# A change to a kernel

A Trainium2 kernel in raw Bass. Each change is traced through the code before it is run; then its result is given, and at the end why.

## The inputs

The reference program's inputs, by name, type and shape:

~~~text
x: float32 [4, 512, 512]
ctx_1024: float32 [4, 512, 256]
L0_xattn_Wq: float32 [512, 512]
L0_xattn_bq: float32 [512]
L0_xattn_Wk: float32 [256, 512]
L0_xattn_bk: float32 [512]
L0_xattn_Wv: float32 [256, 512]
L0_xattn_bv: float32 [512]
L0_xattn_Wkv_dca: float32 [256, 1024]
L0_xattn_bkv_dca: float32 [1024]
L0_xattn_qn_w: float32 [32]
L0_xattn_qn_b: float32 [32]
L0_xattn_kn_w: float32 [32]
L0_xattn_kn_b: float32 [32]
L0_xattn_kn_dca_w: float32 [32]
L0_xattn_kn_dca_b: float32 [32]
L0_xattn_Wo: float32 [512, 512]
L0_xattn_bo: float32 [512]
L0_ffn_Wr: float32 [512, 7]
L0_ffn_br: float32 [7]
L0_ffn_gate_bias: float32 [7]
L0_ffn_Wup: float32 [7, 512, 512]
L0_ffn_bup: float32 [7, 512]
L0_ffn_Wgate: float32 [7, 512, 512]
L0_ffn_bgate: float32 [7, 512]
L0_ffn_Wdown: float32 [7, 512, 512]
L0_ffn_bdown: float32 [7, 512]
L0_ffn_Wsu: float32 [512, 512]
L0_ffn_bsu: float32 [512]
L0_ffn_Wsg: float32 [512, 512]
L0_ffn_bsg: float32 [512]
L0_ffn_Wsd: float32 [512, 512]
L0_ffn_bsd: float32 [512]
~~~

## The kernel

This version passes the check below. Parts that the changes do not touch are left out, as marked.

~~~python
from contextlib import ExitStack
import numpy as np
import concourse.bass as bass
from concourse import mybir
F32 = mybir.dt.float32
F16 = mybir.dt.float16
BF16 = mybir.dt.bfloat16
I32 = mybir.dt.int32
U32 = mybir.dt.uint32
ALU = mybir.AluOpType
ACT = mybir.ActivationFunctionType
AX = mybir.AxisListType
ds = bass.ds
P = 128
B = 4
S = 512
D = 512
C = 256
H = 16
HD = D // H
NDCA = 16
NMAIN = S - NDCA
TB = S // P
NT = B * TB
KD = D // P
KC = C // P
CH = D // P
E = 7
NM = 3
TOP = 2
NBLK = (B * S * TOP + E * (P - 1)) // P
NSLOT = NBLK * P
NFIRST = 8
NBASE = 4
WS = 16.0
QS = 32.0
LN_EPS = 1e-5
HEAD_EPS = 1e-6
VSEG = 5
PAIR = 2
# ... lines 41 to 47 stand in the diff
        return
    eng.wait_ge(sem, value)
class Map:
    def __init__(self, nc, base, limit):
        self.nc, self.at, self.limit = nc, base, limit
    def __call__(self, name, shape, dt):
        size = int(np.prod(shape[1:])) * (2 if dt in (F16, BF16) else 4)
        t = self.nc.alloc_sbuf_tensor_at(name, shape, dt, offset=self.at)
        self.at += -(-size // 32) * 32
        assert self.at <= self.limit, (name, self.at, self.limit)
        return t
def build(nc, t, out, upto=99, dbg=None):
    ctx = ExitStack()
    mine = []
    def sem(name):
        mine.append(nc.alloc_semaphore(name=name))
        return mine[-1]
# ... lines 65 to 70 left out
    with ctx:
        q_dram = dram("q_dram", (3, B * D, S), F16)
        k_dram = dram("k_dram", (3, B * D, S), F16)
# ... lines 74 to 78 left out
        PER_E = W_BYTES // E
# ... lines 80 to 85 left out
        O_BYTES = B * KD * 2 * S * 2
# ... lines 87 to 89 left out
        ident_b = const("ident_b", [P, P], BF16)
        ones = const("ones", [P, 2, HD], F32)
# ... lines 92 to 103 left out
        bias = nc.alloc_sbuf_tensor_at("bias", [P, 2, D], F32, offset=AUX_AT)
        WO_AT = SBUF_HI - CONST - 2 * KD * D * 2
        wo = nc.alloc_sbuf_tensor_at("wo", [P, 2, KD, D], F16, offset=WO_AT)
        V_AT = (WO_AT - V_BYTES) // 32 * 32
        v_all = nc.alloc_sbuf_tensor_at("v_all", [P, VSEG, B * H, HD], F32, offset=V_AT)
        O_AT = V_AT - O_BYTES
        oT_all = nc.alloc_sbuf_tensor_at("oT_all", [P, B, KD, 2, S], F16, offset=O_AT)
        zero = nc.alloc_sbuf_tensor_at("zero", [P, D], F32, offset=O_AT + (B - 1) * KD * 2 * S * 2)
        half_sb = Map(nc, SBUF_LO, V_AT)
        q_st = half_sb("q_st", [P, 2, 2, CH, PAIR * P], F16)
        k_st = half_sb("k_st", [P, 2, 2, CH, PAIR * P], F16)
        HALVES_AT = half_sb.at
        STK_AT = SBUF_LO + E_EARLY * PER_E
# ... lines 117 to 123 stand in the diff
        qk_stored = [[sem(f"{x}_stored{k}") for k in range(2)] for x in "qk"]
# ... lines 125 to 130 stand in the diff
        mine.clear()
        def load_half(eng, raw, loaded, k, half, m):
            shared = isinstance(k, int) and k in (0, E + 1)
            src = s_dram[m][:, ds(half * 2, 2), :] if shared else w_dram[m][:, ds((k - 1) * KD + half * 2, 2), :]
            eng.dma_start(raw, src).then_inc(loaded, 16)
        def split_half(pool, raw, loaded, arrived, k, half, m, n, piece):
            x = (k % E if isinstance(k, int) else k) * 2 + half
            hi, lo = (w_exp[:, ds(x, 1), m, y, :, :].rearrange("p o k n -> p (o k n)") for y in range(2))
            w = raw.rearrange("p k n -> p (k n)")
            ws = ws_tile[:, :].broadcast_to([P, KD // 2 * D])
            if piece == 0:
                pool.wait_ge(loaded, 16 * arrived)
                pool.tensor_tensor(hi, w, ws, ALU.mult).then_inc(w_scaled, 1)
            elif piece == 1:
                pool.wait_ge(w_scaled, 2 * n + 1)
                pool.tensor_tensor(seen[:, :], ws_tile[:, :], ws_tile[:, :], ALU.add)
                pool.tensor_scalar(w, w, WS, 0.0, ALU.mult, ALU.add).then_inc(w_scaled, 1)
            else:
                pool.wait_ge(w_scaled, 2 * n + 2)
                pool.tensor_tensor(lo, w, hi, ALU.subtract).then_inc(split_done, 1)
        def scale_half(act, raw, loaded, arrived, k, half, m, n, piece):
            hi = w_exp[:, k % E * 2 + half, m, 0, :, :]
            if piece == 0:
                act.wait_ge(loaded, 16 * arrived)
                act.activation(hi, raw, ACT.Copy, scale=WS).then_inc(w_scaled, 1)
            else:
                act.wait_ge(w_scaled, 2 * n + 1)
                act.activation(raw, raw, ACT.Copy, scale=WS).then_inc(w_scaled, 1)
# ... lines 159 to 170 left out
def project(nc, t, sem, g_):
    ident, ident_b, ones, v_all, m_main, m_dca, wo = (
        g_[k] for k in ("ident", "ident_b", "ones", "v_all", "m_main", "m_dca", "wo"))
    q_dram, k_dram = g_["q_dram"], g_["k_dram"]
    sb = Map(nc, g_["HALVES_AT"], g_["V_AT"])
# ... lines 176 to 181 left out
    sb = Map(nc, g_["STK_AT"] + 2 * SLOTS * S * 2, g_["V_AT"])
# ... lines 183 to 217 left out
    s = {n: sem("p_" + n) for n in names.split()}
# ... lines 219 to 221 left out
    with ExitStack() as ps:
        def bank(name):
            return ps.enter_context(nc.psum_tensor(name, [P, 512], F32))
        psX, psC, psQ, psK, psV, psQT, psKT = (bank("p_" + n) for n in ("psX", "psC", "psQ", "psK", "psV", "psQT", "psKT"))
# ... lines 226 to 239 left out
        def store(sp, b, j):
# ... lines 241 to 244 left out
            for buf, dst, hi, lo, done in ((q_st, q_dram, "q_h", "q_l", st_q), (k_st, k_dram, "k_h", "k_l", st_k)):
                sp.wait_ge(s[hi], g + 1)
                sp.wait_ge(s[lo], g + 1)
                for r, part in enumerate((0, 0, 1) if dst is q_dram else (0, 1, 0)):
                    d = dst[r, ds(b * D, D), slot * PAIR * P:(slot + 1) * PAIR * P]
                    sp.dma_start(d.rearrange("(c p) t -> p c t", p=P), buf[:, slot, part]).then_inc(done[slot], 16)
        def later(b, j, n):
            return (b, j + n) if j + n < TB else (b + 1, j + n - TB)
        def earlier(b, j, n):
            return (b, j - n) if j >= n else (b - 1, j - n + TB)
        def w_view(w, natural):
            return w.rearrange("p (h two d) -> p h two d" if natural else "p (two h d) -> p h two d", two=2, d=HD)
        def k_cols(w):
            return w_view(w, True)[:, :, 0, :]
        def v_cols(w):
            return w_view(w, True)[:, :, 1, :]
        def v_view(b, seg):
            return v_all[:, seg, ds(b * H, H), :]
# ... lines 263 to 268 stand in the diff
        @block.sync
        def _(sp):
            def rows(name):
                return t[name].rearrange("(k p) n -> p k n", p=P)
            load(sp, 0, 0)
            sp.dma_start(wq_raw[:, :, :], rows("L0_xattn_Wq")).then_inc(s["wq_ld"], 16)
            load(sp, 0, 1)
            sp.dma_start(wkv_raw[:, :, 0:D], rows("L0_xattn_Wk")).then_inc(s["wkv_ld"], 16)
            sp.dma_start(wkv_raw[:, :, D:2 * D], rows("L0_xattn_Wv")).then_inc(s["wkv_ld"], 16)
            sp.dma_start(wdca_raw[:, :, :], rows("L0_xattn_Wkv_dca")).then_inc(s["wdca_ld"], 16)
            load(sp, 0, 2)
            sp.dma_start(wo_raw[:, :, :], rows("L0_xattn_Wo")).then_inc(s["wo_ld"], 16)
            def steps(b, last):
                for j in range(TB):
                    if not (last and j >= TB - 3):
                        load(sp, b, j + 3)
                    if j % PAIR and not (isinstance(b, int) and b == 0 and j == 1):
# ... lines 286 to 293 left out
        def _(pool):
# ... lines 295 to 305 left out
            pool.memset(ones[:, 0, HD // 2:HD], 0.0).then_inc(s["masks"], 1)
            pool.memset(cTm[:, :, :, :], 0.0).then_inc(s["masks"], 1)
            pool.memset(cTd[:, :, :, :], 0.0).then_inc(s["masks"], 1)
            for n, (src, dst) in enumerate(((wkv_raw, wkv), (wdca_raw, wdca))):
                for c in range(KC):
                    pool.wait_ge(s["w_hi"], KC * n + c + 2)
                    pool.tensor_tensor(w_view(dst[:, 1, c, :], False), w_view(src[:, c, :], n == 0), w_view(dst[:, 0, c, :], False),
                                       ALU.subtract).then_inc(s["w_lo"], 1)
            def mid(b, j):
                g = g_of(b, j)
                pool.wait_ge(s["hr_r"], g + 1)
                for n, (src, dst, dn, free) in enumerate(((qf, qn, "qn_r", "qT_t"), (kf, kn, "kn_r", "kT_t"))):
                    at_least(pool, s[free], g)
                    r = hr[:, j % 2, n * H:(n + 1) * H].unsqueeze(2).broadcast_to([P, H, HD])
                    pool.tensor_tensor(dst[:, :].rearrange("p (h d) -> p h d", d=HD),
                                       src[:, j % 2].rearrange("p (h d) -> p h d", d=HD), r, ALU.mult).then_inc(s[dn], 1)
            def back(b, j):
                g = g_of(b, j)
                for buf, src, hi, dn in ((q_st, qa, "q_h", "q_l"), (k_st, ka, "k_h", "k_l")):
                    pool.wait_ge(s[hi], g + 1)
                    c = (j % PAIR) * P
                    pool.tensor_tensor(buf[:, j // PAIR, 1, :, c:c + P], src[:, :, :],
                                       buf[:, j // PAIR, 0, :, c:c + P], ALU.subtract).then_inc(s[dn], 1)
# ... lines 329 to 335 left out
            pool.tensor_tensor(wo[:, 1].rearrange("p k n -> p (k n)"), wo_raw[:, :, :].rearrange("p k n -> p (k n)"),
                               wo[:, 0].rearrange("p k n -> p (k n)"), ALU.subtract).then_inc(s["wo_lo"], 1)
# ... lines 338 to 342 left out
        def _(act):
# ... lines 344 to 348 left out
            for v, n in ((0, P), (1, P - NDCA)):
                for half, name in ((0, "L0_xattn_bk"), (1, "L0_xattn_bv")):
                    act.dma_start(bkv[0:n, v, half * D:(half + 1) * D], t[name].partition_broadcast(n)).then_inc(s["b_loaded"], 16)
# ... lines 352 to 358 left out
            def front(b, j):
# ... lines 360 to 362 left out
                act.activation(xT[:, j % 2, 0], psX[:, :].rearrange("p (k n) -> p k n", n=P), ACT.Copy).then_inc(s["xT_h"], 1)
                act.wait_ge(s["cT_t"], g + 1)
                pc = psC[:, 0:C].rearrange("p (k n) -> p k n", n=P)
                if j < TB - 1:
                    at_least(act, s["v_mm"], g - 1)
                    act.activation(cT[:, j % 2, 0], pc, ACT.Copy).then_inc(s["cT_h"], 1)
                else:
# ... lines 370 to 372 left out
                    act.activation(cTd[:, 0, :, m:P], pc[:, :, m:P], ACT.Copy).then_inc(s["cT_h"], 1)
# ... lines 374 to 382 left out
            def back(b, j):
# ... lines 384 to 386 left out
                for buf, a, p_t, tt, dn, hi, lo, stored, w in (
# ... lines 388 to 393 left out
                    ins = act.activation(a[:, :, 0:m], pt[:, :, 0:m], ACT.Identity,
                                         scale=affine_s[:, w:w + 1], bias=affine_s[:, w + 1:w + 2])
                    if m < P:
                        ins = act.activation(a[:, :, m:P], pt[:, :, m:P], ACT.Identity,
                                             scale=affine_s[:, 4:5], bias=affine_s[:, 5:6])
# ... lines 399 to 437 left out
        def _(dve):
            sums = [0]
# ... lines 440 to 481 left out
            def mid(b, j):
# ... lines 483 to 489 left out
                dve.scalar_tensor_tensor(heads(kf[:, j % 2]), heads(psK[:, :]), 1.0 / WS, k_cols(bkv[:, var, :]), ALU.mult, ALU.add).then_inc(s["k_ev"], 1)
                dve.wait_ge(s["v_mm"], g + 1)
                v_out = heads(vf[:, :]) if var else v_view(b, j)
                dve.scalar_tensor_tensor(v_out, heads(psV[:, :]), 1.0 / WS, v_cols(bkv[:, var, :]), ALU.mult, ALU.add).then_inc(s["v_ev"], 1)
# ... lines 494 to 498 left out
                dve.tensor_reduce(hv[:, j % 2], sq[:, :, :].rearrange("p n (h d) -> p (n h) d", d=HD), AX.X, ALU.add).then_inc(s["hv_s"], 1)
                dve.wait_ge(s["hv_s"], g + 1)
                dve.tensor_scalar(hv[:, j % 2], hv[:, j % 2], 1.0 / HD, HEAD_EPS, ALU.mult, ALU.add).then_inc(s["hv_r"], 1)
            def mid_b(b, j):
# ... lines 503 to 505 left out
                dve.reciprocal(hr[:, j % 2], hs_[:, j % 2]).then_inc(s["hr_r"], 1)
# ... lines 507 to 521 left out
            for c in range(KD):
                dve.tensor_reduce(wsum[:, c, :], heads(wq_raw[:, c, :]), AX.X, ALU.add).then_inc(s["w_sum"], 1)
            sums[0] = KD
            dve.wait_ge(s["w_sum"], KD)
            for c in range(KD):
                ins = dve.scalar_tensor_tensor(heads(wq_raw[:, c, :]), wsum[:, c, :].unsqueeze(2).broadcast_to([P, H, HD]), -1.0 / HD,
                                               heads(wq_raw[:, c, :]), ALU.mult, ALU.add)
            ins.then_inc(s["w_cent"], 1)
            dve.wait_ge(s["w_hi"], 1)
            dve.scalar_tensor_tensor(wq[:, 1].rearrange("p k n -> p (k n)"), wq_raw[:, :, :].rearrange("p k n -> p (k n)"),
                                     WS, wq[:, 0].rearrange("p k n -> p (k n)"), ALU.mult, ALU.subtract).then_inc(s["wq_lo"], 1)
# ... lines 533 to 549 left out
        def _(pe):
            pe.wait_ge(s["masks"], 1)
            def front(b, j):
# ... lines 553 to 555 left out
                for c in range(KD):
                    ins = pe.transpose(psX[:, c * P:(c + 1) * P], xn[:, j % 2, c * P:(c + 1) * P], ident[:, :])
                ins.then_inc(s["xT_t"], 1)
                pe.wait_ge(c_ld[j % 2], 16 * (b * (TB // 2) + j // 2 + 1))
                at_least(pe, s["cT_l"], g)
                for c in range(KC):
                    ins = pe.transpose(psC[:, c * P:(c + 1) * P], c_in[:, j % 2, c * P:(c + 1) * P], ident[:, :])
                ins.then_inc(s["cT_t"], 1)
            def product(dst, terms):
                for n, (a, w) in enumerate(terms):
                    ins = pe.matmul(dst, a, w, start=(n == 0), stop=(n == len(terms) - 1))
# ... lines 567 to 569 left out
            def mid(b, j):
# ... lines 571 to 574 left out
                product(psQ[:, :], passes(xT[:, j % 2], wq, slice(0, D), KD)).then_inc(s["q_mm"], 1)
# ... lines 576 to 584 left out
            def back(b, j):
                g = g_of(b, j)
                for src, dst, rdy, used, dn in ((qn, psQT, "qn_r", "qa_r", "qT_t"), (kn, psKT, "kn_r", "ka_r", "kT_t")):
# ... lines 588 to 591 left out
                    for c in range(CH):
                        ins = pe.transpose(dst[:, c * P:(c + 1) * P], src[:, c * P:(c + 1) * P], ident[:, :])
                    ins.then_inc(s[dn], 1)
            def steps(b, first, last):
                for j in range(TB):
                    nxt = (b, j + 1) if j < TB - 1 else (b + 1, 0)
                    if not (last and j == TB - 1):
                        front(*nxt)
                    mid(b, j)
                    if j:
                        back(b, j - 1)
                    elif not first:
                        back(b - 1, TB - 1)
            front(0, 0)
            pe.wait_ge(s["a_loaded"], 16 * 6)
            pe.transpose(psKT[:, 0:6], affine[:, :], ident[0:6, 0:6]).then_inc(s["aff_t"], 1)
            steps(0, True, False)
            with pe.Fori(1, B - 1) as b:
                steps(b, False, False)
            steps(B - 1, False, True)
# ... lines 612 to 662 stand in the diff
            for buf, dst, done, parts in ((g_["q_st"], q_dram, g_["qk_stored"][0], (0, 0, 1)), (g_["k_st"], k_dram, g_["qk_stored"][1], (0, 1, 0))):
                for r, part in enumerate(parts):
                    d = dst[r, (B - 1) * D:B * D, pair * PAIR * P:(pair + 1) * PAIR * P]
                    sp.dma_start(d.rearrange("(c p) t -> p c t", p=P), buf[:, pair, part]).then_inc(done[pair], 16)
            for u in range(N):
                if u == 2 * G - 1:
                    for q in g_["qk_stored"][0] + g_["qk_stored"][1]:
                        sp.wait_ge(q, 3 * 16 * NT // PAIR // 2)
# ... lines 671 to 688 stand in the diff
            pool.wait_ge(s["sel"], 1)
            pool.memset(g_["ws_tile"][:, :], WS).then_inc(g_["split_done"], 1)
            pool.wait_ge(g_["split_done"], 1)
            sel = k_stk[K3:KR, :, :]
            pool.affine_select(out=sel, in_=sel, compare_op=ALU.is_ge, fill=0.0, base=NMAIN - 1,
                               pattern=[[0, SLOTS], [-1, S]], channel_multiplier=1000).then_inc(s["sel"], 1)
            pool.wait_ge(s["sel"], 2)
            pool.affine_select(out=sel, in_=sel, compare_op=ALU.is_ge, fill=0.0, base=1000 - NMAIN,
# ... lines 697 to 820 stand in the diff
                at_least(pe, s["exp"], TB * w + k - 1)
                pe.matmul(psT[:, k % 2], k_stk[0:KR, w % SLOTS, k * P:(k + 1) * P], q_stk[0:KR, w % SLOTS, :],
                          start=True, stop=True).then_inc(s["t_mm"], 1)
            def four(dst, stationary, gr, moving, first, last):
                for j in range(G):
# ... lines 826 to 870 stand in the diff
    low = Map(nc, SBUF_LO + E_EARLY * g_["PER_E"], g_["O_AT"])
    xn2 = low("xn2", [P, NT, D], F32)
    XT_AT = low.at
    xT_all = low("xT_all", [P, B, KD, 2, S], F16)
    nT = low("nT", [P, KD, P], F32)
    logits = low("logits", [P, NT, E], F32)
    R = [P, NT, E]
    br = low("br", [P, E], F32)
    gb = low("gb", [P, E], F32)
    tri = low("tri", [P, P], F32)
    ones = low("ones_r", [P, P], F32)
    ramp_i = low("ramp_i", [P, E], I32)
    ramp = low("ramp", [P, E], F32)
    bidx_i = low("bidx_i", [P, NBLK], I32)
    bidx = low("bidx", [P, NBLK], F32)
    lg, bg, eq, cand, prod, member, within, tile_n, scan_a, scan_b, place = (
        low("r_" + n, R, F32) for n in "lg bg eq cand prod member within tile_n scan_a scan_b place".split())
    oh = [low(f"oh{k}", R, F32) for k in range(TOP)]
    top = low("top", [P, NT], F32)
    sel = low("sel_l", [P, TOP, NT], F32)
# ... lines 891 to 910 left out
    sb = Map(nc, g_["V_AT"], g_["WO_AT"])
# ... lines 912 to 927 left out
    s = {n: sem("o_" + n) for n in names.split()}
# ... lines 929 to 939 left out
    with ExitStack() as ps:
        def bank(name):
            return ps.enter_context(nc.psum_tensor(name, [P, 512], F32))
# ... lines 943 to 953 left out
        def _(sp):
# ... lines 955 to 977 left out
            for b in range(B // 2, B):
                sp.wait_ge(s["xT_l"], TB * (b + 1))
                sp.dma_start(g_["xT_dram"][:, (b - B // 2) * KD * 2 * S:(b - B // 2 + 1) * KD * 2 * S],
                             xT_all[:, b, :, :, :].rearrange("p k x s -> p (k x s)")).then_inc(xT_st[b - B // 2], 16)
# ... lines 982 to 996 left out
            pool.tensor_tensor(x_in[:, 0], g_["a_raw"][:, 0, :], g_["a_raw"][:, 1, :], ALU.add).then_inc(s["xb_r"], 1)
# ... lines 998 to 1062 left out
        def _(dve):
# ... lines 1064 to 1086 left out
            def turned_low(n):
                dve.wait_ge(s["xT_h"], n + 1)
                at = slice(n % TB * P, (n % TB + 1) * P)
# ... lines 1090 to 1216 left out
        def _(pe):
            def turn(n):
# ... lines 1219 to 1221 left out
                for c in range(KD):
                    ins = pe.transpose(psN[n % 2][:, c * P:(c + 1) * P], xn2[:, n, c * P:(c + 1) * P], ident[:, :])
                ins.then_inc(s["nT_t"], 1)
            def attended(n):
# ... lines 1226 to 1228 left out
                for i, (q, x, y) in enumerate(terms):
                    ins = pe.matmul(psY[n % 2][:, :], oT_all[:, b, q, x, j * P:(j + 1) * P], wo[:, y, q, :],
                                    start=(i == 0), stop=(i == len(terms) - 1))
                ins.then_inc(s["y_mm"], 1)
            def scores(n):
                pe.wait_ge(s["nT_c"], n + 1)
                if n == 0:
                    pe.wait_ge(s["r_loaded"], 16)
                for q in range(KD):
                    ins = pe.matmul(psR[:, n * (E + 1):n * (E + 1) + E], nT[:, q, :], wr[:, q, :], start=(q == 0), stop=(q == KD - 1))
                ins.then_inc(s["r_mm"], 1)
# ... lines 1240 to 1252 left out
            def product(dst, terms):
                for i, (a, b) in enumerate(terms):
                    ins = pe.matmul(dst[:, :], a, b, start=(i == 0), stop=(i == len(terms) - 1))
                return ins
            def up(grp, c):
                free("u", grp, c)
                pe.wait_ge(s["xT_l"], TB * grp + TB)
                at = slice(c * P, (c + 1) * P)
                product(chunk_bank("u", grp, c), [(weight(0, y, q)[:, at], xT_all[:, grp, q, x, :]) for q in range(KD)
                                                  for x, y in ((0, 0), (1, 0), (0, 1))]).then_inc(s["u_mm"], 1)
            def gate(grp, c):
                free("g", grp, c)
                pe.wait_ge(s["u_l"], KD * grp + KD)
                at = slice(c * P, (c + 1) * P)
                product(chunk_bank("g", grp, c), [(weight(1, y, q)[:, at], uT[grp][:, q, x, :]) for q in range(KD)
                                                  for x, y in ((0, 0), (1, 0), (0, 1))]).then_inc(s["g_mm"], 1)
            def down(grp, j):
                free("d", grp, j)
                pe.wait_ge(s["g_l"], KD * grp + KD)
                at = slice(j * P, (j + 1) * P)
# ... lines 1273 to 1306 left out
def routed(nc, t, sem, g_):
    w_exp, blk_k, blk_w, ident, seen, ws_tile, bias = (
        g_[k] for k in "w_exp blk_k blk_w ident seen ws_tile bias".split())
    tag = "e_"
    N = NBLK
    sb = Map(nc, SBUF_LO + E * g_["PER_E"], g_["AUX_AT"])
# ... lines 1313 to 1319 left out
    raw = sb("e_raw", [P, 2, 2, D], F32)
# ... lines 1321 to 1323 left out
    raw_ld = [sem("e_raw_loaded0"), sem("e_raw_loaded1")]
# ... lines 1325 to 1341 left out
    with ExitStack() as ps:
        def bank(name):
            return ps.enter_context(nc.psum_tensor(tag + name, [P, 512], F32))
        psX, psU, psUT, psG, psGT, psY = (bank(n) for n in ("psX", "psU", "psUT", "psG", "psGT", "psY"))
# ... lines 1346 to 1402 left out
        def _(act):
            def hi_part(dst, src):
                return act.activation(dst, src[:, :].rearrange("p (k n) -> p k n", n=P), ACT.Copy)
# ... lines 1406 to 1459 left out
        def _(pe):
            def transposes(dst, src, done):
                for c in range(KD):
                    ins = pe.transpose(dst[:, c * P:(c + 1) * P], src[:, c * P:(c + 1) * P], ident[:, :])
                ins.then_inc(done, 1)
            def product(dst, a, w, m, chunks=range(KD)):
# ... lines 1466 to 1469 left out
                for k, (stationary, moving) in enumerate(terms):
                    ins = pe.matmul(dst[:, :], stationary, moving, start=(k == 0 and chunks[0] == 0),
# ... lines 1472 to 1509 left out
def late(nc, t, sem, g_, out):
    w_exp, slot, prob, pmat, ident, xT, of, b_up, b_gate = (
        g_[k] for k in "w_exp slot prob pmat ident xT_late of_first b_up b_gate".split())
    GRP = (NT - NFIRST) // TB
    K3 = 3 * (E + 1)
    low = Map(nc, SBUF_LO, SBUF_LO + g_["PER_E"])
    yr0 = low("l_yr0", [P, 6, TOP, D], F32)
    sb = Map(nc, g_["LATE_AT"], g_["WO_AT"] + 2 * KD * D * 2)
# ... lines 1518 to 1759 left out
~~~

## The check

Each version is built for the chip and then run in the instruction-level simulator with its race detector on. The run must end, and the outputs must be finite and agree with the reference within bounds. A version can fail by a data race, a semaphore race, a deadlock, NaN or inf, wrong values, a read of memory that it has not written, or a refusal by the build. The simulator fills memory that was never written with NaN and refuses most reads of bytes that still belong to an earlier tile.

## Change 1, to the kernel above

~~~diff
--- before.py
+++ after.py
@@ -41,7 +41,7 @@
 UNROLL = 4
 E_EARLY = 2
 HEAD_GROUP = 4
-SLOTS = HEAD_GROUP + 1
+SLOTS = HEAD_GROUP
 SBUF_LO, SBUF_HI = 16512, 229344
 def at_least(eng, sem, value):
     if isinstance(value, int) and value <= 0:
@@ -117,7 +117,11 @@
         stk_sb = Map(nc, STK_AT, STK_AT + 2 * SLOTS * S * 2)
         q_stk = stk_sb("q_stk", [P, SLOTS, S], F16)
         k_stk = stk_sb("k_stk", [P, SLOTS, S], F16)
-        a_raw = nc.alloc_sbuf_tensor_at("a_raw", [P, 2, D], F32, offset=stk_sb.at)
+        A_RAW_AT = stk_sb.at
+        a_raw = nc.alloc_sbuf_tensor_at("a_raw", [P, 2, D], F32, offset=A_RAW_AT)
+        late_heads = Map(nc, O_AT + (B - 1) * KD * 2 * S * 2 + 2 * S * 2, O_AT + O_BYTES)
+        q_hi = late_heads("q_hi", [P, 2, S], F16)
+        k_hi = late_heads("k_hi", [P, 2, S], F16)
         w_names = ("L0_ffn_Wup", "L0_ffn_Wgate", "L0_ffn_Wdown")
         s_dram = [t[n].rearrange("(k p) n -> p k n", p=P) for n in ("L0_ffn_Wsu", "L0_ffn_Wsg", "L0_ffn_Wsd")]
         w_dram = [t[n].rearrange("e (k p) n -> p (e k) n", p=P) for n in w_names]
@@ -125,6 +129,7 @@
         x0_loaded = sem("x0_loaded")
         bo_loaded = sem("bo_loaded")
         stk_loaded = [sem(f"stack_loaded{n}") for n in range(SLOTS)]
+        hi_loaded = [sem(f"hi_loaded{n}") for n in range(2)]
         xs_zeroed = sem("xs_zeroed")
         split_done = sem("w_split_done")
         w_scaled = sem("w_scaled")
@@ -263,6 +268,9 @@
         def first_heads(sp):
             for q in st_q + st_k:
                 sp.wait_ge(q, 3 * 16 * (B - 1))
+            for gr in range(2):
+                for stk, dr in ((g_["q_hi"], q_dram), (g_["k_hi"], k_dram)):
+                    sp.dma_start(stk[:, gr, :], dr[0, gr * P:(gr + 1) * P, :]).then_inc(g_["hi_loaded"][gr], 16)
             for u in range(SLOTS):
                 for stk, dr in ((g_["q_stk"], q_dram), (g_["k_stk"], k_dram)):
                     sp.dma_start(stk[0:3 * HD, u, :], dr[:, u * HD:(u + 1) * HD, :]).then_inc(g_["stk_loaded"][u], 16)
@@ -612,51 +620,44 @@
             back(B - 1, TB - 1)
 SCALE = float(HD) ** -0.5
 def attend(nc, t, sem, g_):
-    ident_b, ones, v_all, oT_all, q_stk, k_stk, zero, loaded = (
-        g_[k] for k in "ident_b ones v_all oT_all q_stk k_stk zero stk_loaded".split())
+    ident_b, ones, v_all, oT_all, q_stk, k_stk, q_hi, k_hi, zero, loaded, hi_loaded = (
+        g_[k] for k in "ident_b ones v_all oT_all q_stk k_stk q_hi k_hi zero stk_loaded hi_loaded".split())
     q_dram, k_dram = g_["q_dram"], g_["k_dram"]
     N = B * H
     G = HEAD_GROUP
-    LAG = G + 2
+    NG = N // G
     RING = (5, 5, 6, 7)
     SUMS = G + 1
     K3 = 3 * HD
     KR = K3 + 2
-    LAST = N + LAG + 4
+    PERIODS = NG + 3
     raw = g_["a_raw"]
-    sb = Map(nc, g_["STK_AT"] + 2 * SLOTS * S * 2 + 2 * D * 4, g_["O_AT"])
-    nm = sb("nm", [P, 2, TB, 2], BF16)
+    sb = Map(nc, g_["A_RAW_AT"] + 2 * D * 4, g_["O_AT"])
+    nm = sb("nm", [P, TB, G, HD], BF16)
     p_t = [sb(f"p_t{k}", [P, RING[k], S], F32) for k in range(TB)]
     p_sum = sb("p_sum", [P, SUMS, S], F32)
     d_rec = sb("d_rec", [P, S // HD, 2], F32)
     r_main = sb("r_main", [P, 2, S], F32)
     r_dca = sb("r_dca", [P, S], F32)
-    names = """sel max m_mm mrow s_mm t_mm exp sum_1 sum_2 sums_mm d_mm v_mm dca_mm d_seen d_rec rec_main rec_dca o_main o_dca o_sum o_hi o_lo"""
+    names = """sel nm0 max m_mm mrow s_mm t_mm exp sum_1 sums_mm d_mm v_mm dca_mm d_seen d_rec rec_main rec_dca o_main o_dca o_sum o_hi o_lo"""
     s = {n: sem("a_" + n) for n in names.split()}
     raw_ld = sem("a_raw_loaded")
     zeroed = sem("a_zeroed")
     CLEAR_AT = 2 * G
     with ExitStack() as ps:
-        psS = ps.enter_context(nc.psum_tensor("a_psS", [P, 2, 512], F32))
+        psS = ps.enter_context(nc.psum_tensor("a_psS", [P, G, 512], F32))
         psT = ps.enter_context(nc.psum_tensor("a_psT", [P, 2, 512], F32))
-        psM = ps.enter_context(nc.psum_tensor("a_psM", [P, 512], F32))
         psO = ps.enter_context(nc.psum_tensor("a_psO", [P, 512], F32))
-        psOd = ps.enter_context(nc.psum_tensor("a_psOd", [P, 512], F32))
-        psD = ps.enter_context(nc.psum_tensor("a_psD", [P, 512], F32))
+        psX = ps.enter_context(nc.psum_tensor("a_psX", [P, 512], F32))
         block = ps.enter_context(nc.Block())
-        def head(u):
-            return 0 <= u < N
-        def group(u, p):
-            v = u - LAG
-            return v // G, 2 * (v % G) + p
-        def there(gr):
-            return 0 <= gr < N // G
+        def scored(p):
+            return 0 <= p < NG
         def probs(n, k):
             return p_t[k][:, n % RING[k], :]
         early = [(m, k, half) for m in range(NM) for k in range(E_EARLY) for half in range(2)]
-        def early_at(u):
-            n, j = divmod(u - 2 * G, G)
-            return (n, j) if u >= 2 * G and n < len(early) else (None, j)
+        def early_of(p):
+            n = p - 2
+            return n if 0 <= n < len(early) else None
         @block.sync
         def _(sp):
             pair = TB // PAIR - 1
@@ -671,18 +672,23 @@
                 n = u - CLEAR_AT
                 if n == 0:
                     sp.wait_ge(zeroed, 1)
+                gr = u // G + 1
+                if u % G == 0 and 2 <= gr < NG:
+                    sp.wait_ge(s["s_mm"], TB * (gr - 1))
+                    for stk, dr in ((q_hi, q_dram), (k_hi, k_dram)):
+                        sp.dma_start(stk[:, gr % 2, :], dr[0, gr * P:(gr + 1) * P, :]).then_inc(hi_loaded[gr % 2], 16)
+                if u >= SLOTS:
+                    sp.wait_ge(s["t_mm"], TB * (u - SLOTS + 1))
+                    for stk, dr in ((q_stk, q_dram), (k_stk, k_dram)):
+                        sp.dma_start(stk[0:K3, u % SLOTS, :], dr[:, u * HD:(u + 1) * HD, :]).then_inc(loaded[u % SLOTS], 16)
                 if 0 <= n < NBLK:
                     sp.dma_start(g_["xs_dram"][n * P:(n + 1) * P, :], zero[:, :]).then_inc(g_["xs_zeroed"], 16)
-                if u < SLOTS:
-                    continue
-                at_least(sp, s["t_mm"], TB * (u - SLOTS + 1))
-                for stk, dr in ((q_stk, q_dram), (k_stk, k_dram)):
-                    sp.dma_start(stk[0:K3, u % SLOTS, :], dr[:, u * HD:(u + 1) * HD, :]).then_inc(loaded[u % SLOTS], 16)
             sp.wait_ge(g_["split_done"], len(early) + 1)
             sp.dma_start(raw[:, 0, :], t["x"].rearrange("b s d -> (b s) d")[0:P, :]).then_inc(g_["x0_loaded"], 16)
             sp.dma_start(raw[:, 1, :], t["L0_xattn_bo"].partition_broadcast(P)).then_inc(g_["bo_loaded"], 16)
         @block.gpsimd
         def _(pool):
+            pool.memset(nm[:, :, :, :], 0.0).then_inc(s["nm0"], 1)
             pool.memset(zero[:, :], 0.0).then_inc(zeroed, 1)
             pool.wait_ge(zeroed, 1)
             pool.memset(k_stk[K3:KR, :, :], QS).then_inc(s["sel"], 1)
@@ -697,124 +703,137 @@
                                pattern=[[0, SLOTS], [1, S]], channel_multiplier=-1000).then_inc(s["sel"], 1)
             def p_sums(w):
                 at_least(pool, s["sums_mm"], (w - SUMS) // G + 1)
-                t_ = p_sum[:, w % SUMS, :]
                 pool.wait_ge(s["exp"], TB * w + 2)
-                pool.tensor_tensor(t_, probs(w, 0), probs(w, 1), ALU.add).then_inc(s["sum_1"], 1)
-                pool.wait_ge(s["exp"], TB * w + 3)
-                pool.wait_ge(s["sum_1"], w + 1)
-                pool.tensor_tensor(t_, t_, probs(w, 2), ALU.add).then_inc(s["sum_2"], 1)
+                pool.tensor_tensor(p_sum[:, w % SUMS, :], probs(w, 0), probs(w, 1), ALU.add).then_inc(s["sum_1"], 1)
             def load(n):
                 m, k, half = early[n]
                 g_["load_half"](pool, raw[:, :, :], raw_ld, k, half, m)
+            def low(n, piece):
+                m, k, half = early[n]
+                g_["split_half"](pool, raw[:, :, :], raw_ld, n + 1, k, half, m, n, piece)
             load(0)
-            for u in range(LAST):
-                gr, h = group(u, 0)
-                if head(u - 2):
-                    p_sums(u - 2)
-                if there(gr - 1) and h == 2:
-                    pool.wait_ge(s["o_main"], gr)
-                    pool.wait_ge(s["o_dca"], gr)
-                    pool.tensor_tensor(r_main[:, (gr - 1) % 2], r_main[:, (gr - 1) % 2], r_dca[:, :], ALU.add).then_inc(s["o_sum"], 1)
-                if there(gr - 1) and h == 6:
-                    b, c = divmod(gr - 1, KD)
-                    pool.wait_ge(s["o_hi"], gr)
-                    pool.tensor_tensor(oT_all[:, b, c, 1, :], r_main[:, (gr - 1) % 2], oT_all[:, b, c, 0, :], ALU.subtract).then_inc(s["o_lo"], 1)
-                n, j = early_at(u)
-                if n is not None and j == 2:
-                    m, k, half = early[n]
-                    g_["split_half"](pool, raw[:, :, :], raw_ld, n + 1, k, half, m, n, 2)
-                    if n + 1 < len(early):
+            for p in range(PERIODS):
+                n = early_of(p)
+                for i in range(TB):
+                    if i == 0 and scored(p - 3):
+                        pool.wait_ge(s["o_main"], p - 2)
+                        pool.wait_ge(s["o_dca"], p - 2)
+                        pool.tensor_tensor(r_main[:, (p - 3) % 2], r_main[:, (p - 3) % 2], r_dca[:, :], ALU.add).then_inc(s["o_sum"], 1)
+                    if scored(p - 1):
+                        p_sums(G * (p - 1) + i)
+                    if i == 2 and scored(p - 3):
+                        b, c = divmod(p - 3, KD)
+                        pool.wait_ge(s["o_hi"], p - 2)
+                        pool.tensor_tensor(oT_all[:, b, c, 1, :], r_main[:, (p - 3) % 2], oT_all[:, b, c, 0, :], ALU.subtract).then_inc(s["o_lo"], 1)
+                    if n is not None and i in (1, 3):
+                        low(n, 1 if i == 1 else 2)
+                    if n is not None and i == 3 and n + 1 < len(early):
                         pool.wait_ge(g_["split_done"], n + 2)
                         load(n + 1)
         @block.scalar
         def _(act):
+            def max_row(n):
+                act.wait_ge(s["m_mm"], n // G + 1)
+                at_least(act, s["t_mm"], TB * (n - SLOTS + 1))
+                act.activation(q_stk[K3:KR, n % SLOTS, :], psX[n % G * HD:n % G * HD + 2, :], ACT.Copy, scale=1.0 / QS).then_inc(s["mrow"], 1)
             def exps(w, k):
                 act.wait_ge(s["t_mm"], TB * w + k + 1)
                 if w >= RING[k]:
                     act.wait_ge(s["v_mm"], TB * ((w - RING[k]) // G) + k + 1)
-                    if k < TB - 1:
-                        act.wait_ge(s["sum_2"], w - RING[k] + 1)
-                    else:
+                    if k < 2:
+                        act.wait_ge(s["sum_1"], w - RING[k] + 1)
+                    elif k == TB - 1:
                         act.wait_ge(s["dca_mm"], (w - RING[k]) // G + 1)
                 act.activation(probs(w, k), psT[:, k % 2], ACT.Exp, scale=SCALE / (QS * QS)).then_inc(s["exp"], 1)
-            def hi_part(gr, h):
-                if there(gr - 1) and h == 5:
-                    b, c = divmod(gr - 1, KD)
-                    act.wait_ge(s["o_sum"], gr)
-                    if b == B - 1 and c == 0:
-                        act.wait_ge(g_["xs_zeroed"], 16 * NBLK)
-                    act.activation(oT_all[:, b, c, 0, :], r_main[:, (gr - 1) % 2], ACT.Copy).then_inc(s["o_hi"], 1)
-            for u in range(LAST):
-                for p in range(2):
-                    if head(u - 2):
-                        exps(u - 2, 2 * p)
-                        exps(u - 2, 2 * p + 1)
-                    if p == 0 and head(u - 1):
-                        act.wait_ge(s["m_mm"], u)
-                        act.activation(q_stk[K3:KR, (u - 1) % SLOTS, :], psM[0:2, :], ACT.Copy, scale=1.0 / QS).then_inc(s["mrow"], 1)
-                    hi_part(*group(u, p))
-                n, j = early_at(u)
-                if n is not None and j < 2:
-                    m, k, half = early[n]
-                    if n == 0 and j == 0:
-                        for q in g_["qk_stored"][0] + g_["qk_stored"][1]:
-                            act.wait_ge(q, 3 * 16 * NT // PAIR // 2)
-                    g_["scale_half"](act, raw[:, :, :], raw_ld, n + 1, k, half, m, n, j)
+            def hi_part(gr):
+                b, c = divmod(gr, KD)
+                act.wait_ge(s["o_sum"], gr + 1)
+                if b == B - 1 and c == 0:
+                    act.wait_ge(g_["xs_zeroed"], 16 * NBLK)
+                if b == B - 1 and c == 1:
+                    act.wait_ge(s["s_mm"], TB * NG)
+                act.activation(oT_all[:, b, c, 0, :], r_main[:, gr % 2], ACT.Copy).then_inc(s["o_hi"], 1)
+            for p in range(PERIODS):
+                n = early_of(p)
+                for i in range(TB):
+                    if i == 0 and scored(p - 1):
+                        for h in range(G):
+                            max_row(G * (p - 1) + h)
+                    if scored(p - 1):
+                        for k in range(TB):
+                            exps(G * (p - 1) + i, k)
+                    if i == 1 and scored(p - 3):
+                        hi_part(p - 3)
+                    if n is not None and i == 0:
+                        m, k, half = early[n]
+                        if n == 0:
+                            for q in g_["qk_stored"][0] + g_["qk_stored"][1]:
+                                act.wait_ge(q, 3 * 16 * NT // PAIR // 2)
+                        g_["scale_half"](act, raw[:, :, :], raw_ld, n + 1, k, half, m, n, 0)
         @block.vector
         def _(dve):
             def blocks(x):
                 return x.rearrange("p (a o) -> p a o", o=HD)
             def spread(which):
                 return d_rec[:, :, which:which + 1].broadcast_to([P, S // HD, HD])
-            def inverse(gr, h):
-                if there(gr) and h == 4:
-                    dve.wait_ge(s["d_mm"], gr + 1)
-                    at_least(dve, s["o_lo"], gr - 1)
-                    dve.transpose(r_main[:, gr % 2], psD[:, :]).then_inc(s["d_seen"], 1)
-                if there(gr) and h == 5:
-                    dve.wait_ge(s["d_seen"], gr + 1)
-                    at_least(dve, s["rec_dca"], gr)
-                    dve.reciprocal(d_rec[:, :, :], blocks(r_main[:, gr % 2])[:, :, 0:HD // 2 + 1:HD // 2]).then_inc(s["d_rec"], 1)
-                    dve.wait_ge(s["d_rec"], gr + 1)
-                    dve.transpose(blocks(r_main[:, gr % 2]), spread(0)).then_inc(s["rec_main"], 1)
-                if there(gr) and h == 6:
-                    at_least(dve, s["o_sum"], gr)
-                    dve.transpose(blocks(r_dca[:, :]), spread(1)).then_inc(s["rec_dca"], 1)
-                if there(gr) and h == 7:
-                    dve.wait_ge(s["v_mm"], TB * (gr + 1))
-                    dve.wait_ge(s["rec_main"], gr + 1)
-                    dve.tensor_tensor(r_main[:, gr % 2], psO[:, :], r_main[:, gr % 2], ALU.mult).then_inc(s["o_main"], 1)
-                if there(gr - 1) and h == 0:
-                    dve.wait_ge(s["dca_mm"], gr)
-                    dve.wait_ge(s["rec_dca"], gr)
-                    dve.tensor_tensor(r_dca[:, :], psOd[:, :], r_dca[:, :], ALU.mult).then_inc(s["o_dca"], 1)
-            for u in range(LAST):
-                for p in range(2):
-                    inverse(*group(u, p))
-                    if head(u):
-                        dve.wait_ge(s["s_mm"], 2 * u + p + 1)
-                        at_least(dve, s["m_mm"], u - 1)
-                        pair = nm[:, u % 2, 2 * p:2 * p + 2, :]
-                        dve.tensor_reduce(pair[:, :, 0:1].rearrange("p q o -> p (q o)"), psS[:, :, 0:NMAIN], AX.X, ALU.max, negate=True)
-                        dve.tensor_reduce(pair[:, :, 1:2].rearrange("p q o -> p (q o)"), psS[:, :, NMAIN:S], AX.X, ALU.max, negate=True).then_inc(s["max"], 1)
+            def maxima(p, i):
+                dve.wait_ge(s["s_mm"], TB * p + i + 1)
+                at_least(dve, s["m_mm"], p)
+                dve.tensor_reduce(nm[:, i, :, 0:1].rearrange("p h o -> p (h o)"), psS[:, :, 0:NMAIN], AX.X, ALU.max, negate=True)
+                dve.tensor_reduce(nm[:, i, :, 1:2].rearrange("p h o -> p (h o)"), psS[:, :, NMAIN:S], AX.X, ALU.max, negate=True).then_inc(s["max"], 1)
+            def turned_sums(gr):
+                dve.wait_ge(s["d_mm"], gr + 1)
+                at_least(dve, s["o_lo"], gr - 1)
+                dve.transpose(r_main[:, gr % 2], psX[:, :]).then_inc(s["d_seen"], 1)
+            def inverses(gr):
+                dve.wait_ge(s["d_seen"], gr + 1)
+                at_least(dve, s["rec_dca"], gr)
+                dve.reciprocal(d_rec[:, :, :], blocks(r_main[:, gr % 2])[:, :, 0:HD // 2 + 1:HD // 2]).then_inc(s["d_rec"], 1)
+                dve.wait_ge(s["d_rec"], gr + 1)
+                at_least(dve, s["o_sum"], gr)
+                dve.transpose(blocks(r_dca[:, :]), spread(1)).then_inc(s["rec_dca"], 1)
+                dve.transpose(blocks(r_main[:, gr % 2]), spread(0)).then_inc(s["rec_main"], 1)
+            def scaled_dca(gr):
+                dve.wait_ge(s["dca_mm"], gr + 1)
+                dve.wait_ge(s["rec_dca"], gr + 1)
+                dve.tensor_tensor(r_dca[:, :], psX[:, :], r_dca[:, :], ALU.mult).then_inc(s["o_dca"], 1)
+            def scaled_main(gr):
+                dve.wait_ge(s["v_mm"], TB * (gr + 1))
+                dve.wait_ge(s["rec_main"], gr + 1)
+                dve.tensor_tensor(r_main[:, gr % 2], psO[:, :], r_main[:, gr % 2], ALU.mult).then_inc(s["o_main"], 1)
+            dve.wait_ge(s["nm0"], 1)
+            for p in range(PERIODS):
+                gr = p - 2
+                for i in range(TB):
+                    if i == 3 and scored(gr):
+                        scaled_dca(gr)
+                    if scored(p):
+                        maxima(p, i)
+                    if i == 1 and scored(gr):
+                        turned_sums(gr)
+                    if i == 2 and scored(gr):
+                        inverses(gr)
+                    if i == 3 and scored(gr):
+                        scaled_main(gr)
         @block.tensor
         def _(pe):
-            def scores(u, p):
-                if p == 0:
-                    pe.wait_ge(loaded[u % SLOTS], 32 * (u // SLOTS + 1))
-                at_least(pe, s["max"], 2 * u + p)
-                for i in range(2):
-                    q = 2 * p + i
-                    ins = pe.matmul(psS[:, i], q_stk[0:K3, u % SLOTS, q * P:(q + 1) * P], k_stk[0:K3, u % SLOTS, :], start=True, stop=True)
+            def scores(p, i):
+                if i == 0:
+                    pe.wait_ge(hi_loaded[p % 2], 32 * (p // 2 + 1))
+                at_least(pe, s["max"], TB * p + i)
+                for h in range(G):
+                    at = slice(h * HD, (h + 1) * HD)
+                    ins = pe.matmul(psS[:, h], q_hi[at, p % 2, i * P:(i + 1) * P], k_hi[at, p % 2, :], start=True, stop=True, tile_position=(h * HD, 0))
                 ins.then_inc(s["s_mm"], 1)
-            def max_rows(w):
-                pe.wait_ge(s["max"], 2 * w + 2)
-                at_least(pe, s["mrow"], w)
+            def max_rows(gr):
+                pe.wait_ge(s["max"], TB * (gr + 1))
+                at_least(pe, s["o_dca"], gr - 1)
                 for q in range(TB):
-                    ins = pe.matmul(psM[0:2, q * P:(q + 1) * P], nm[:, w % 2, q, :], ident_b[:, :], start=True, stop=True)
+                    ins = pe.matmul(psX[:, q * P:(q + 1) * P], nm[:, q, :, :].rearrange("p h o -> p (h o)"), ident_b[:, :], start=True, stop=True)
                 ins.then_inc(s["m_mm"], 1)
             def scores_t(w, k):
                 if k == 0:
+                    pe.wait_ge(loaded[w % SLOTS], 32 * (w // SLOTS + 1))
                     pe.wait_ge(s["mrow"], w + 1)
                     if w == 0:
                         pe.wait_ge(s["sel"], 3)
@@ -826,45 +845,50 @@
                     n = gr * G + j
                     ins = pe.matmul(dst[j * HD:(j + 1) * HD, :], stationary(n), moving(n), start=first, stop=last, tile_position=(0, j * HD))
                 return ins
-            def denominators(gr, last):
-                if not last:
-                    at_least(pe, s["d_seen"], gr)
-                    pe.wait_ge(s["sum_2"], (gr + 1) * G)
-                    four(psD, lambda n: ones[:, 0, :], gr, lambda n: p_sum[:, n % SUMS, :], True, False).then_inc(s["sums_mm"], 1)
-                else:
-                    four(psD, lambda n: ones[:, 1, :], gr, lambda n: probs(n, TB - 1), False, True).then_inc(s["d_mm"], 1)
+            def sums(gr):
+                pe.wait_ge(s["mrow"], min(G * (gr + 2), N))
+                pe.wait_ge(s["sum_1"], (gr + 1) * G)
+                four(psX, lambda n: ones[:, 0, :], gr, lambda n: p_sum[:, n % SUMS, :], True, False).then_inc(s["sums_mm"], 1)
+                pe.wait_ge(s["exp"], TB * (gr * G + G - 1) + 3)
+                four(psX, lambda n: ones[:, 0, :], gr, lambda n: probs(n, 2), False, False)
+            def last_sums(gr):
+                pe.wait_ge(s["exp"], TB * (gr * G + G))
+                four(psX, lambda n: ones[:, 1, :], gr, lambda n: probs(n, TB - 1), False, True).then_inc(s["d_mm"], 1)
             def values(gr, k):
                 if k == 0:
                     at_least(pe, s["o_main"], gr)
                 pe.wait_ge(s["exp"], TB * (gr * G + G - 1) + k + 1)
                 four(psO, lambda n: v_all[:, k, n, :], gr, lambda n: probs(n, k), k == 0, k == TB - 1).then_inc(s["v_mm"], 1)
             def dca(gr):
-                at_least(pe, s["o_dca"], gr)
-                four(psOd, lambda n: v_all[:, TB, n, :], gr, lambda n: probs(n, TB - 1), True, True).then_inc(s["dca_mm"], 1)
+                pe.wait_ge(s["d_seen"], gr + 1)
+                four(psX, lambda n: v_all[:, TB, n, :], gr, lambda n: probs(n, TB - 1), True, True).then_inc(s["dca_mm"], 1)
             def chunk(gr, h):
-                if h in (0, 1):
-                    values(gr, h)
-                if h in (2, 3):
-                    if h == 3:
-                        pe.wait_ge(s["exp"], TB * (gr * G + G))
-                    denominators(gr, h == 3)
-                if h in (4, 5):
-                    values(gr, h - 2)
+                if h == 0:
+                    values(gr, 0)
+                if h == 1:
+                    values(gr, 1)
+                if h == 2:
+                    sums(gr)
+                if h == 3:
+                    last_sums(gr)
+                if h == 4:
+                    values(gr, 2)
+                if h == 5:
+                    dca(gr)
                 if h == 6:
-                    dca(gr)
-            for u in range(LAST):
-                for p in range(2):
-                    if head(u - 2):
-                        scores_t(u - 2, 2 * p)
-                    if head(u):
-                        scores(u, p)
-                    if head(u - 2):
-                        scores_t(u - 2, 2 * p + 1)
-                    gr, h = group(u, p)
-                    if there(gr):
-                        chunk(gr, h)
-                    if p == 0 and head(u - 1):
-                        max_rows(u - 1)
+                    values(gr, 3)
+            for p in range(PERIODS):
+                if scored(p - 1):
+                    max_rows(p - 1)
+                for i in range(TB):
+                    if scored(p):
+                        scores(p, i)
+                    for half in range(2):
+                        if scored(p - 1):
+                            scores_t(G * (p - 1) + i, 2 * half)
+                            scores_t(G * (p - 1) + i, 2 * half + 1)
+                        if scored(p - 2):
+                            chunk(p - 2, 2 * i + half)
 def output(nc, t, sem, g_):
     w_exp, ident, oT_all, wo, slot, prob, pmat, blk_k, blk_w, b_up, b_gate = (
         g_[k] for k in "w_exp ident oT_all wo slot prob pmat blk_k blk_w b_up b_gate".split())
~~~

### Trace

1. Hunks in order.
 - `SLOTS` goes from 5 to 4; it sizes q_stk, k_stk and stk_loaded, and sets the base of project's second Map.
 - New `A_RAW_AT`, plus `q_hi` and `k_hi` laid over oT_all's last batch, and the two-entry semaphore list `hi_loaded`.
 - `first_heads` loads hi groups 0 and 1.
 - attend: nm becomes [P, TB, G, HD]; psS has 4 banks, and psX replaces psM, psD and psOd; sum_2 goes and nm0 comes.
 - SP: hi reloads. Pool: one p_sum add, and split pieces 1 and 2. ACT: four max_rows per group. DVE and PE: a schedule by periods.
 - Numbers: N=64, G=4, NG=16, PERIODS=19, KR=98.

2. Space. STK_AT = 16512 + 2·24576 = 65664. The stacks take 8192 bytes, so A_RAW_AT = 73856 and attend's Map starts at 77952. Its contents: nm 1024, p_t 23·2048 = 47104, p_sum 10240, d_rec 128, r_main 4096, r_dca 2048, which is 64640 and ends at 142592. The old version ended at 80000 + 32 + 63584 = 143616. The new end is lower, so the limit O_AT holds. PSUM: 4+2+1+1 = 8 banks, which just fits.

3. Overlay of q_hi and k_hi. One [b, c] block of oT_all is 2·512·2 = 2048 bytes. `zero` covers (3,0), q_hi (3,1), k_hi (3,2). Could ACT write oT_all over live heads? hi_part for b=3, c=1 has `act.wait_ge(s["s_mm"], TB * NG)`, which is all 64 scores. c=2 follows on ACT, and Pool's low half waits on o_hi. Closed.

 Could project still use those bytes when first_heads writes them? The old pass gives O_AT ≥ 143616, so V_AT ≥ 176384 and q_hi starts at or above 170240. Project's second Map starts at 73856 and would need over 96384 bytes to reach it. Its allocations are left out. The visible buffers are mostly 2 to 8 KiB each, and part of them sits in the first Map, so a reach that far is not shown. This stays a residual risk.

4. hi loads. Groups 0 and 1 come after `sp.wait_ge(q, 3 * 16 * (B - 1))`, which covers batch 0 (rows 0 to 511, groups 0 to 3). At u=4 gr=2 waits s_mm 4, and slot 0's group 0 has been scored. At u=8 gr=3 waits 8. At u=56 gr=15 waits 56. Batch 1 begins at gr=4 (u=12), after the full-store wait at u=7. PE waits `32 * (p // 2 + 1)`: 32 for p=0 and 1, 64 for p=2, 256 for p=15. Each slot has one pair of DMAs in flight, and the full count is awaited before the next. Row 0 is the hi part for both q and k.

5. scores. K=32 operands start at 0, 32, 64 and 96, the row tiles are (32h, 0), and each h has its own psS bank. The Trainium skill on TensorE permits those row positions, and its PSUM page forbids different row tiles in one bank; here bank h only ever meets row tile h. Overwrite: PE waits max ≥ 4p+i, which is the previous reduction. The hi-only maximum differs slightly, but the same shift enters numerator and denominator, so it cancels.

6. nm and the max rows. Pool zeroes nm, and DVE waits nm0 before its strided writes. max_rows multiplies a full 128-column stationary by ident_b, so every psX partition is written, with the maxima at 32h and 32h+1. ACT reads `psX[n % G * HD:n % G * HD + 2, :]`, starting on a quadrant, into rows 96 and 97. The reuse of nm waits m_mm ≥ p, which is max_rows(p-1). The reuse of the q_stk row waits t_mm ≥ 4(n-3); for n=4 that is 4, head 0 finished. SP's load goes to rows 0 to 95, disjoint from ACT's rows.

7. psX has several users. In period p the order on PE is max_rows(p-1), sums(p-2), last_sums, dca.
 - max_rows then sums: the wait on mrow is min(4p, 64). p=2: 8; p=16: 64; p=17: capped at 64. ACT's reads are complete.
 - sums: start clears each quadrant once; the p_sum, k=2 and k=3 matmuls accumulate, with no other psX write between (the interleaved work goes to psT).
 - dca waits `s["d_seen"], gr + 1`, so DVE's transpose has read the sums.
 - max_rows(p) in the next period waits o_dca ≥ p-1, so scaled_dca(p-2) has read.
 - First trip: max_rows(1) after ACT's read of max_rows(0) has only o_dca ≥ 0. Does anything order it? scores_t(3,0), earlier on PE, waited mrow ≥ 4. Closed.

8. Probability rings. In period p, w = 4(p-1)+i. For k=0 and 1, w-5 at i=1 is the first head of group p-2; its values 0 and 1 run on PE at i=0. For k=2, w-6 meets group p-2 at i=2, and values 2 is PE's chunk h=4, before scores_t(w,2). For k=3, w-7 meets it at i=3; values 3 is h=6, before scores_t(w,3), and dca was at h=5. The sum readers: Pool reads k=0 and 1, guarded by sum_1. k=2 is now read by sums on PE, issued before values 2, and the skill says matmuls complete in program order, so v_mm covers it. k=3 is read by last_sums, values 3 and dca, all covered.

9. p_sum ring. For w = 4(p-1)+1, Pool waits sums_mm ≥ p-1, set by sums(p-2) in PE's i=1. That needs sum_1 ≥ 4(p-1), made in period p-1, and max rows that need only Pool's work of earlier periods. The exps for the scores_t in front need sum_1 only up to w-4. No cycle.

10. DVE order. turned_sums sits after maxima(p,1), so scores(p,2) is already free to go. scaled_dca at i=3 waits dca_mm, which PE issues at i=2 without needing maxima(p,3). maxima(p,3) precedes scaled_main, so the next max_rows can proceed. inverses waits o_sum ≥ gr, from Pool's i=0 of the same period, which needs only period p-1 results.
 Is d_rec overwritten while `spread(0)` reads it, now that rec_dca is incremented first? scaled_main(gr-1) waited rec_main ≥ gr on DVE before the next reciprocal. Closed. r_main is rewritten only after o_lo ≥ gr-1, which is the last reader two groups back.

11. Stack loads: u=4 waits t_mm 4; u=63 waits 240. PE waits loaded 32·(w//4+1). Hi group gr is issued at u=4(gr-1), behind a load that waits on group gr-3, scored transposed in period gr-2, so it cannot hold up period gr in a circle.

12. Early weights. ACT's piece 0 raises w_scaled to 2n+1. Pool's piece 1 waits for exactly that, writes raw in place and raises 2n+2; piece 2 waits 2n+2. The next ACT increment needs raw_ld 16·(n+2), loaded only after split_done n+2. The two incrementers alternate in a fixed order. n runs 0..11 for p=2..13, and SP's 13 is reached. The operands are SBUF fp32 on Pool, which is legal; Pool touches no PSUM.

13. Tail. p=16: max_rows(15); p=17: chunk 15; p=18: o_sum, o_hi, o_lo for group 15. The zeroing DMAs span u=8..45, long before hi_part(12) at p=15 waits for 608. Whether the g_ mapping carries the new names is in lines left out.

14. Weighing. No ordering, value or space fault was found. The riskiest new access is the shared psX bank, closed by the waits on mrow, `d_seen` and `o_dca`; next is the early DMA into q_hi, which rests on project's unseen extents. The forecast is a pass.

Verdict before the run: it passes the check (chance of passing: 79 in 100).

### Result

The version passed the check. It also gave the right result on a Trainium2 chip.

## Why change 1 passed

A near version deadlocked:

~~~text
DeadlockException: Deadlock detected!
simulate(): machine quiescent with 35 timeline(s) still parked — deadlock:
  core 0 I-2370: parked on SemWait { wait: SyncWait { sync_type: semaphore, id: 121, ant_name: Some("a_t_mm"), wait_mode: sem_ge_imm, wait_value: Some(236), wait_reg: None }, receive_overhead_ns: 0 }
  core 0 I-2707: parked on SemWait { wait: SyncWait { sync_type: semaphore, id: 122, ant_name: Some("a_exp"), wait_mode: sem_ge_imm, wait_value: Some(234), wait_reg: None }, receive_overhead_ns: 35 }
[cut]
~~~

From that version to this one:

~~~diff
--- before.py
+++ after.py
@@ -749,7 +749,8 @@
                 b, c = divmod(gr, KD)
                 act.wait_ge(s["o_sum"], gr + 1)
-                if b == B - 1:
+                if b == B - 1 and c == 0:
+                    act.wait_ge(g_["xs_zeroed"], 16 * NBLK)
+                if b == B - 1 and c == 1:
                     act.wait_ge(s["s_mm"], TB * NG)
-                    act.wait_ge(g_["xs_zeroed"], 16 * NBLK)
                 act.activation(oT_all[:, b, c, 0, :], r_main[:, gr % 2], ACT.Copy).then_inc(s["o_hi"], 1)
             for p in range(PERIODS):
~~~

The tightest place is the overlay: `q_hi` lies on block (3,1) of `oT_all` and `k_hi` on (3,2), while block (3,0) holds only `zero`. Before ACT writes (3,1), the code makes it wait for all 64 increments of `s_mm`. The rule, from the code: that wait may stand only where PE can reach its last `scores` without anything ACT does later.

In the near version every `b == B - 1` part waited, so group 12 did, at p=15, i=1. ACT stopped there after `exps(57, 3)`, with `exp` at 232. PE still issues `scores(15, 2)`, making `s_mm` 63, and two products for head 58, making `t_mm` 234. Then `scores_t(58, 2)` needs `exp` 233, so `scores(15, 3)` never comes. The printed parks fit: 236 on `a_t_mm` is SP's load at u=62, and 234 on `a_exp` is Pool's `p_sums(58)`. ACT's and PE's parks are not in the printed part, so those two are likely.

Now `if b == B - 1 and c == 1:` moves the wait to group 13, at p=16. PE scored period 15 in full before then, and its period 15 products do not wait on that ACT step. Group 12 keeps only the `xs_zeroed` wait, at 608, which protects `zero`.

The trace in hindsight. The forecast was right. Step 3 decided it for the overwrite, but no step tested whether ACT's wait for 64 scores could block PE, the near version's failure. Step 2 is false in "80000 + 32 + 63584 = 143616": the buffers other than nm take 63616, giving 143648. Step 3 carries it: "O_AT ≥ 143616", "176384", "170240" and "96384" still hold as lower bounds, but the old pass gives 143648, 176416, 170272 and 96416. Neither changes the finding. Step 12's "The operands are SBUF fp32" does not hold for piece 2: its `hi` and `lo` lie in `w_exp`, whose 14·3·2·1024 elements per partition would not fit SBUF as fp32, so they are 2-byte; Pool ran that piece before the change too. Project's extents (steps 3 and 14) and the names in `g_` (step 13) rested on left-out lines; the pass settles both for the simulator run.

To carry over. When a buffer is overlaid on a later output and a wait guards the overwrite, place that wait in the engine's loop by hand and check that the awaited last increment needs nothing the waiting engine does afterwards; put it at the first write that really overlaps.
